# A change to a kernel

A Trainium2 kernel in Tile. Each change is traced through the code before it is run; then its result is given, and at the end why.

## The reference

~~~python
import numpy as np
import jax
import jax.numpy as jnp
def _softmax(x, axis=-1):
    return jax.nn.softmax(x, axis=axis)
def _gelu(x):
    return jax.nn.gelu(x, approximate=True)
def _silu(x):
    return jax.nn.silu(x)
def _sigmoid(x):
    return jax.nn.sigmoid(x)
def _layernorm(x, axis=-1, eps=1e-05):
    m = jnp.mean(x, axis=axis, keepdims=True)
    v = jnp.var(x, axis=axis, keepdims=True)
    return (x - m) / jnp.sqrt(v + eps)
def _scatter_add(tgt, idx, src, axis=0):
    return tgt.at[idx].add(src)
def _segment_sum(src, seg, n):
    return jax.ops.segment_sum(src, seg, n)
kernel_name = 'mk_seq_postln_d1_jaxref_r4_1a40e1'
def setup_inputs(seed: int=0):
    np.random.seed(seed)
    _w = jnp.asarray
    def _L0_attn_setup():
        import jax, jax.numpy as jnp
        import numpy as np
        import math
        B, N, E, D = (4, 2048, 256, 64)
        key = jax.random.key(seed)
        kx, kq, kk, kv, ko = jax.random.split(key, 5)
        x = jax.random.normal(kx, (B, N, E), dtype=jnp.float32)
        wq = jnp.sign(jax.random.normal(kq, (D, E), dtype=jnp.float32)) / math.sqrt(E)
        wk = jnp.sign(jax.random.normal(kk, (D, E), dtype=jnp.float32)) / math.sqrt(E)
        wv = jnp.sign(jax.random.normal(kv, (D, E), dtype=jnp.float32)) / math.sqrt(E)
        wo = jnp.sign(jax.random.normal(ko, (E, D), dtype=jnp.float32)) / math.sqrt(D)
        return {'x': x, 'wq': wq, 'wk': wk, 'wv': wv, 'wo': wo}
    _L0_attn_in = _L0_attn_setup()
    def _L0_ffn_setup():
        import jax, jax.numpy as jnp
        import numpy as np
        D_IN, D_HID = (256, 1024)
        def _ternary(key, shape):
            return jax.random.randint(key, shape, -1, 2).astype(jnp.float32)
        def _tlin(x, w, s):
            return jnp.einsum('bsi,oi->bso', x, w) * s
        key = jax.random.key(seed)
        ks = jax.random.split(key, 12)
        inv = lambda fan: 1.0 / np.sqrt(fan).astype(np.float32)
        return {'x': jax.random.normal(ks[0], (4, 512, D_IN), dtype=jnp.float32), 'w1_w': _ternary(ks[1], (D_HID, D_IN)), 'w1_s': jax.random.uniform(ks[2], (D_HID,), dtype=jnp.float32) * inv(D_IN), 'w2_w': _ternary(ks[3], (D_HID, D_IN)), 'w2_s': jax.random.uniform(ks[4], (D_HID,), dtype=jnp.float32) * inv(D_IN), 'h1_w': _ternary(ks[5], (D_HID, D_HID)), 'h1_s': jax.random.uniform(ks[6], (D_HID,), dtype=jnp.float32) * inv(D_HID), 'h2_w': _ternary(ks[7], (D_HID, D_HID)), 'h2_s': jax.random.uniform(ks[8], (D_HID,), dtype=jnp.float32) * inv(D_HID), 'w3_w': _ternary(ks[9], (D_IN, D_HID)), 'w3_s': jax.random.uniform(ks[10], (D_IN,), dtype=jnp.float32) * inv(D_HID)}
    _L0_ffn_in = _L0_ffn_setup()
    _d = {'L0_attn_x': _L0_attn_in['x'], 'L0_attn_wq': _L0_attn_in['wq'], 'L0_attn_wk': _L0_attn_in['wk'], 'L0_attn_wv': _L0_attn_in['wv'], 'L0_attn_wo': _L0_attn_in['wo'], 'L0_ffn_w1_w': _L0_ffn_in['w1_w'], 'L0_ffn_w1_s': _L0_ffn_in['w1_s'], 'L0_ffn_w2_w': _L0_ffn_in['w2_w'], 'L0_ffn_w2_s': _L0_ffn_in['w2_s'], 'L0_ffn_h1_w': _L0_ffn_in['h1_w'], 'L0_ffn_h1_s': _L0_ffn_in['h1_s'], 'L0_ffn_h2_w': _L0_ffn_in['h2_w'], 'L0_ffn_h2_s': _L0_ffn_in['h2_s'], 'L0_ffn_w3_w': _L0_ffn_in['w3_w'], 'L0_ffn_w3_s': _L0_ffn_in['w3_s']}
    _x0 = _d['L0_attn_x']
    _d['L0_attn_x'] = jax.random.normal(jax.random.fold_in(jax.random.key(seed), 1), (1, 4096, 256), dtype=_x0.dtype)
    del _x0
    return _d
def reference(L0_attn_x, L0_attn_wq, L0_attn_wk, L0_attn_wv, L0_attn_wo, L0_ffn_w1_w, L0_ffn_w1_s, L0_ffn_w2_w, L0_ffn_w2_s, L0_ffn_h1_w, L0_ffn_h1_s, L0_ffn_h2_w, L0_ffn_h2_s, L0_ffn_w3_w, L0_ffn_w3_s):
    def _L0_attn_ref(x, wq, wk, wv, wo):
        import jax, jax.numpy as jnp
        import numpy as np
        import math
        B, N, E, D = (4, 2048, 256, 64)
        Q = jnp.einsum('bne,de->bnd', x, wq)
        K = jnp.einsum('bne,de->bnd', x, wk)
        V = jnp.einsum('bne,de->bnd', x, wv)
        energy = jnp.einsum('bnd,bne->bde', K, V)
        context = jnp.einsum('bnd,bde->bne', Q, energy)
        context = context * jnp.asarray(math.sqrt(3.0 / D), dtype=context.dtype)
        out = jnp.einsum('bnd,ed->bne', context, wo)
        return out
    def _L0_ffn_ref(x, w1_w, w1_s, w2_w, w2_s, h1_w, h1_s, h2_w, h2_s, w3_w, w3_s):
        import jax, jax.numpy as jnp
        import numpy as np
        D_IN, D_HID = (256, 1024)
        def _ternary(key, shape):
            return jax.random.randint(key, shape, -1, 2).astype(jnp.float32)
        def _tlin(x, w, s):
            return jnp.einsum('bsi,oi->bso', x, w) * s
        h = jax.nn.silu(_tlin(x, w1_w, w1_s)) * _tlin(x, w2_w, w2_s)
        h = jax.nn.gelu(_tlin(h, h1_w, h1_s), approximate=False)
        h = jax.nn.gelu(_tlin(h, h2_w, h2_s), approximate=False)
        return _tlin(h, w3_w, w3_s)
    x = L0_attn_x
    x = _layernorm(x + _L0_attn_ref(x, L0_attn_wq, L0_attn_wk, L0_attn_wv, L0_attn_wo), axis=-1)
    x = _layernorm(x + _L0_ffn_ref(x, L0_ffn_w1_w, L0_ffn_w1_s, L0_ffn_w2_w, L0_ffn_w2_s, L0_ffn_h1_w, L0_ffn_h1_s, L0_ffn_h2_w, L0_ffn_h2_s, L0_ffn_w3_w, L0_ffn_w3_s), axis=-1)
    return x
_drawn_inputs = setup_inputs
def setup_inputs(seed=0):
    import zlib
    import numpy as np
    out = dict(_drawn_inputs(seed))
    spreads = {}
    factors = {'L0_ffn_w1_w': 8.0,
     'L0_ffn_w1_s': 8.0,
     'L0_ffn_w2_w': 8.0,
     'L0_ffn_w2_s': 8.0,
     'L0_ffn_h1_w': 8.0,
     'L0_ffn_h1_s': 8.0,
     'L0_ffn_h2_w': 8.0,
     'L0_ffn_h2_s': 8.0,
     'L0_ffn_w3_w': 8.0,
     'L0_ffn_w3_s': 8.0}
    for name, (base, spread) in spreads.items():
        noise = np.random.default_rng([zlib.crc32(name.encode()), seed]).standard_normal(out[name].shape)
        drawn = base * np.exp(spread * noise) if base else spread * noise
        out[name] = jnp.asarray(drawn.astype(out[name].dtype))
    for name, factor in factors.items():
        out[name] = (out[name] * factor).astype(out[name].dtype)
    return out
~~~

## The kernel

This version passes the check below. Parts that the changes do not touch are left out, as marked.

~~~python
import functools
import math
from collections import deque
from contextlib import ExitStack
import concourse.bass as bass
import concourse.tile as tile
from concourse import mybir
from concourse.masks import make_identity
from concourse._compat import with_exitstack
F32 = mybir.dt.float32
FR = mybir.dt.float32r
BF = mybir.dt.bfloat16
I32 = mybir.dt.int32
AF = mybir.ActivationFunctionType
ALU = mybir.AluOpType
AX = mybir.AxisListType
PSUM = bass.MemoryType.PSUM
DRAM = bass.MemoryType.DRAM
P = 128
B = 32
NTOK = 4096
E = 256
D = 64
H = 1024
T = 512
NT = NTOK // T
NP = NT // 2
NS = T // P
KE = E // P
KH = H // P
HK = KH // 2
EPS = 1e-5
WARM = 6
CSCALE = math.sqrt(3.0 / D)
SPREAD = 2.0**5
S1, S2, S3, S4, A11, A12, A22 = range(7)
AGAIN = [getattr(mybir.EngineType, e) for e in ("Activation", "PE", "DVE", "SP")]
@with_exitstack
def block_kernel(ctx: ExitStack, tc: tile.TileContext, a: dict, out: bass.AP):
    nc = tc.nc
    cp = ctx.enter_context(tc.tile_pool(name="const", bufs=1))
    def const(name, shape, dt=F32):
        return cp.tile(shape, dt, tag=name, name=name)
# ... lines 44 to 53 left out
    eps = const("eps", [P, 1])
    m2hi = const("m2hi", [P, E], FR)
    m2lo = const("m2lo", [P, E], FR)
    flag = const("flag", [1, 1], I32)
    def rstd_of(pool, mv, tag, n=NS):
        r = pool.tile([P, NS], F32, tag=f"r{tag}", name=f"r{tag}")
        nc.vector.tensor_scalar(r[:, :n], mv[:, :n, 1], EPS, None, ALU.add)
        nc.gpsimd.tensor_tensor(r[:, :n], r[:, :n], mhalf[:, :n], ALU.pow)
        return r
    fast = ExitStack()
    fast.enter_context(tc.manual_schedule())
    dp = fast.enter_context(tc.tile_pool(name="dram", bufs=1, space=DRAM))
    bp = fast.enter_context(tc.tile_pool(name="banks", bufs=1, space=PSUM))
    wp = fast.enter_context(tc.tile_pool(name="weights", bufs=1))
    p1 = fast.enter_context(tc.tile_pool(name="one", bufs=1))
    p2 = fast.enter_context(tc.tile_pool(name="two", bufs=2))
    p3 = fast.enter_context(tc.tile_pool(name="three", bufs=3))
    bank = [bp.tile([P, T], F32, tag=f"bank{i}", name=f"bank{i}") for i in range(8)]
# ... lines 72 to 75 left out
    def weight(name, shape):
        return wp.tile(shape, FR, tag=name, name=name)
    w1 = weight("w1", [P, KE, H])
    w2 = weight("w2", [P, KE, H])
    w3 = weight("w3", [P, KH, E])
    wq = weight("wq", [P, KE, P])
    stacks = weight("stk", [P, NT, T])
    stk = [stacks[:, t, :] for t in range(NT)]
    fb = [wp.tile([P, HK, T], F32, tag=f"f{i}", name=f"f{i}") for i in range(6)]
    ops = [(weight(f"hi{i}", [P, HK, T]), weight(f"lo{i}", [P, HK, T])) for i in range(3)]
    xT = wp.tile([P, 2, KE, T], F32, tag="xT", name="xT")
    sw = [
        dp.tile([7, 2, P, HK, T // 2], F32, tag=f"sw{i}", name=f"sw{i}") for i in range(2)
    ]
    x2 = {}
    def load_x(t):
        x = p2.tile([P, NS, E], F32, tag="x", name=f"x{t}")
        for g in range(NS // 2):
            c = slice(2 * g, 2 * g + 2)
            nc.sync.dma_start(out=x[:, c, :], in_=a["x"][t][:, c, :])
        return x
    def attention_out(t):
        ps = []
        for g in range(NS // 2):
            po = aux[g].rearrange("p (j e) -> p j e", j=2)
            for j in range(2):
                q = stk[t][:, (2 * g + j) * P : (2 * g + j + 1) * P]
                nc.tensor.matmul(po[:, j, :], q, m2hi, start=True, stop=False)
                nc.tensor.matmul(po[:, j, :], q, m2lo, start=False, stop=True)
            ps.append(po)
        return ps
    def norm_stats(us, mv, s0):
        st = p2.tile([P, 2, 6], F32, tag="bn", name="bn")
        for j, u in enumerate(us):
            nc.vector.bn_stats(st[:, j, :], u)
        for j in range(len(us)):
            nc.vector.bn_aggr(mv[:, s0 + j, :], st[:, j, :])
    def attend_norm(t, x, ps, pool):
        mv = p2.tile([P, NS, 2], F32, tag="mv1", name=f"mv1_{t}")
        y = pool.tile([P, NS, E], F32, tag=f"x2_{t // 2 % 2}", name=f"x2_{t}", bufs=2)
        r = {}
        x2[t] = y
        def add(g, j=slice(0, 2)):
            u = x[:, 2 * g : 2 * g + 2, :][:, j, :]
            nc.vector.tensor_tensor(u, u, ps[g][:, j, :], ALU.add)
        def stats(g):
            norm_stats([x[:, 2 * g + j, :] for j in range(2)], mv, 2 * g)
        def root(g):
            r[g] = rstd_of(p2, mv[:, 2 * g : 2 * g + 2, :], "a", 2)
        def norm(s, engine=nc.vector):
            engine.tensor_scalar(
                y[:, s, :], x[:, s, :], mv[:, s, 0:1],
                r[s // 2][:, s % 2 : s % 2 + 1], ALU.subtract, ALU.mult,
            )
        def norm_on_act(minus):
            for s in range(NS):
                nc.scalar.activation(
                    y[:, s, :], x[:, s, :], AF.Identity, bias=minus[:, s : s + 1], scale=1.0
                )
                nc.scalar.activation(
                    y[:, s, :], y[:, s, :], AF.Identity, scale=r[s // 2][:, s % 2 : s % 2 + 1]
                )
        def minus_mean():
            m = p2.tile([P, NS], F32, tag="mm", name=f"mm{t}")
            nc.vector.tensor_scalar(m, mv[:, :, 0], -1.0, None, ALU.mult)
            return m
        norm.on_act = norm_on_act, minus_mean
        return add, stats, root, norm
    def turn_on_pe(t, slot):
        hi, lo = slot
        j = t % 2
        def turn(s0, s1):
            for k in range(KE):
                for s in range(s0, s1):
                    nc.tensor.transpose(
                        aux[k][:, s * P : (s + 1) * P], x2[t][:, s, k * P : (k + 1) * P], ident
                    )
        def split(s0, s1):
            c = slice(s0 * P, s1 * P)
            for k in range(KE):
                h = hi[:, 2 * j + k, c]
                nc.scalar.copy(h, aux[k][:, c])
                nc.vector.tensor_tensor(
                    lo[:, 2 * j + k, c], aux[k][:, c], h.bitcast(F32), ALU.subtract
                )
        return turn, split
    moves = deque()
    def move_blocks(t, x):
        n = P // B
        for k in range(KE):
            c = xT[:, t % 2, k, :].rearrange("p (s t) -> p s t", s=NS)
            for i in range(n):
                for q in range(n):
                    moves.append(
                        functools.partial(
                            (nc.sync, nc.gpsimd)[len(moves) % 2].dma_start,
                            out=c[i * B : (i + 1) * B, :, q * B : (q + 1) * B],
                            in_=x[q * B : (q + 1) * B, :, k * P + i * B : k * P + (i + 1) * B],
                        )
                    )
    def move(n):
        for _ in range(min(n, len(moves))):
            moves.popleft()()
    taken = [1]
    def next_slot():
        s = ops[taken[0] % 3]
        taken[0] += 1
        return s
    def convert(src):
        hi, lo = next_slot()
        for h in range(2):
            c = slice(2 * h, 2 * h + 2)
            nc.scalar.copy(hi[:, c, :], src[:, c, :])
            nc.vector.tensor_tensor(
                lo[:, c, :], src[:, c, :], hi[:, c, :].bitcast(F32), ALU.subtract
            )
        return hi, lo
    MOVES = 14
    FILL = {2: 2.0, 3: 4.0, 4: 1.5, 5: 3.5}
    PLACE = {A11: (0, 0), A12: (HK, 0), A22: (HK, T)}
    ORDER = [A11, A12, S2, S1, S3, A22, S4]
    wanted = deque((p, layer, m, h) for p in range(NP) for layer in range(2) for m in ORDER for h in range(2))
    held = deque()
    HELD = 5
    def block(layer, m, h):
        k0, o0 = PLACE[m]
        c = slice(o0 + h * T // 2, o0 + (h + 1) * T // 2)
        return a[f"h{layer + 1}"][:, k0 : k0 + HK, c]
    copies = deque((layer, m, h) for layer in range(2) for m in PLACE for h in range(2))
    products = [0]
    COPY = (1, 2, *range(8, 14), *range(15, 19))
    def copy():
        layer, m, h = copies.popleft()
        nc.sync.dma_start(out=sw[layer][m, h], in_=block(layer, m, h))
    def fetch(most=HELD):
        while wanted and len(held) < most:
            p, layer, m, h = wanted.popleft()
            w = p1.tile([P, HK, T // 2], FR, tag="ws", name=f"ws{m}", bufs=HELD)
            if p == 0 and m in PLACE:
                nc.gpsimd.dma_start(out=w, in_=block(layer, m, h))
            else:
                nc.sync.dma_start(out=w.bitcast(F32), in_=sw[layer][m, h])
            held.append(w)
    def product(ps, part, start):
        for h in range(2):
            w = held.popleft()
            for o in range(2):
                for k in range(HK):
                    for i in range(2):
                        nc.tensor.matmul(
                            ps[2 * h + o], w[:, k, o * P : (o + 1) * P], part[i][:, k, :],
                            start=start and k == 0 and i == 0, stop=k == HK - 1 and i == 1,
                            skip_group_check=True,
                        )
        fetch()
        products[0] += 1
        if products[0] in COPY:
            copy()
        move(MOVES)
    def plus(dst, u, v, op=ALU.add, engine=nc.vector):
        engine.tensor_tensor(dst, u, v, op)
    background = deque()
    owed = [0.0]
    checks_due = [0]
    for_act = deque()
    def fill(us):
        if checks_due[0] > 0:
            checks_due[0] -= 1
            check_job()
            if not isinstance(us, list):
                us -= 1.4
        if isinstance(us, list):
# ... lines 248 to 251 left out
        while background and owed[0] > 0:
            cost, job = background.popleft()
            owed[0] -= cost
            job()
        if not background:
            owed[0] = 0.0
    def square_layer(xb, first, sc, tail, spare, ahead=None):
        ba, bb, bc, bd, b5, b6 = xb
        def gelu(dst, src, o):
            nc.scalar.activation(dst, src, AF.Gelu, scale=sc[:, o : o + 1])
        def both(h):
            c = slice(2 * h, 2 * h + 2)
            plus(ba[:, c], bb[:, c], ba[:, c], ALU.subtract)
            plus(b5[:, c], bd[:, c], ba[:, c], ALU.subtract)
        def c11(o):
            plus(b6[:, o], b6[:, o], be[o])
            gelu(b6[:, o], b6[:, o], o)
        def c22(o):
            plus(bb[:, o], bb[:, o], be[o])
            gelu(bb[:, o], bb[:, o], HK + o)
        def c12(o):
            plus(ba[:, o], ba[:, o], be[o])
            gelu(ba[:, o], ba[:, o], o)
        both(0)
        product(al, first[0], True)
        tail()
        both(1)
        t2 = convert(b5)
        for h in range(2):
            c = slice(2 * h, 2 * h + 2)
            plus(bb[:, c], bd[:, c], bb[:, c], ALU.subtract)
        for o in range(HK):
            nc.scalar.copy(b6[:, o], al[o])
        product(be, first[1], True)
        t1 = convert(ba)
        for h in range(2):
            c = slice(2 * h, 2 * h + 2)
            plus(bc[:, c], bc[:, c], b5[:, c], ALU.subtract)
        for o in range(HK):
            c11(o)
        product(al, t2, False)
        t3 = convert(bb)
        fill(spare[2])
        for o in range(HK):
            nc.scalar.copy(ba[:, o], al[o])
        product(be, t1, True)
        t4 = convert(bc)
        fill(spare[3])
        if for_act:
            for_act.popleft()()
        product(al, t3, False)
        x22 = convert(bd)
        fill(spare[4])
        for o in range(HK):
            nc.scalar.copy(bb[:, o], al[o])
        if for_act:
            for_act.popleft()()
        for o in range(HK):
            c22(o)
        product(al, t4, False)
        n1 = convert(b6)
        fill(spare[5])
        for o in range(HK):
            gelu(b5[:, o], al[o], HK + o)
        product(be, x22, False)
        n2 = convert(b5)
        if ahead:
            ahead(bb)
        for o in range(3):
            c12(o)
        return (b6, ba, b5, bb, bc, bd), (n1, n2), functools.partial(c12, 3)
    att = ExitStack()
    q1 = att.enter_context(tc.tile_pool(name="att1", bufs=1))
    q2 = att.enter_context(tc.tile_pool(name="att2", bufs=2))
    wkv = q1.tile([P, KE, P], F32, tag="wkv", name="wkv")
    wo = q1.tile([D, E], F32, tag="wo", name="wo")
    es = q1.tile([D, 2, D], F32, tag="es", name="es")
    warm = q1.tile([P, T], BF, tag="warm", name="warm")
    nc.vector.memset(warm, 0.0)
    zero = q1.tile([P, P], FR, tag="zero", name="zero")
    nc.vector.tensor_copy(zero, warm[:, :P])
    nc.scalar.dma_start(out=wkv, in_=a["wkv"])
    xt = [fb[t // 2][:, 2 * (t % 2) : 2 * (t % 2) + 2, :] for t in range(NT)]
    last = {}
    for t in range(NT):
        for c in (slice(0, T // 2), slice(T // 2, T)) if t == 0 else (slice(0, T),):
            queue = nc.scalar if t == 1 else nc.sync
            last[t] = queue.dma_start(out=xt[t][:, :, c], in_=a["xt"][t][:, :, c])
    make_identity(nc, ident)
    nc.gpsimd.memset(mhalf, -0.5)
    nc.gpsimd.memset(ones, 1.0)
    nc.gpsimd.memset(row, 1.0)
    nc.gpsimd.memset(eps, EPS)
    nc.scalar.activation(once, mhalf[:, :1], AF.Silu)
    nc.scalar.dma_start(out=wo, in_=a["wo"])
    def raw_blocks(layer, k, raw, queue=nc.sync):
        w = a[f"h{layer + 1}"]
        for j in range(2):
            d = queue.dma_start(
                out=raw[:, 2 * j : 2 * j + 2, :].rearrange("p b o -> p (b o)"),
                in_=w[:, k + j * HK, :],
            )
        return d
    def sums(layer, k, raw):
        a11, a21, a12, a22 = (raw[:, i, :].bitcast(F32) for i in range(4))
        if layer == 0 and k < 2:
            so = [
                p1.tile([P, HK, T // 2], FR, tag="ws", name=f"so{layer}", bufs=HELD)
                .rearrange("p k o -> p (k o)").rearrange("p (m o) -> p m o", m=2)
                for _ in range(2)
            ]
        else:
            so = [
                p1.tile([P, 2, T], FR, tag="so", name=f"so{layer}", bufs=2) for _ in range(2)
            ]
        v = [s[:, i, :] for s in so for i in range(2)]
        def store(i):
            nc.gpsimd.dma_start(
                out=sw[layer][2 * i : 2 * i + 2, :, :, k, :].rearrange("m h p o -> p m h o"),
                in_=so[i].bitcast(F32).rearrange("p m (h o) -> p m h o", h=2),
            )
        def first():
            plus(v[0], a21, a22)
            plus(v[1], v[0].bitcast(F32), a11, ALU.subtract)
            store(0)
        def second():
            plus(v[2], a11, a21, ALU.subtract)
            plus(v[3], a12, v[1].bitcast(F32), ALU.subtract)
            store(1)
        return first, second
    xTr = xT.rearrange("p j k t -> p (j k) t")
    raws = fb[4], fb[5], xTr, fb[3]
    xs = {}
    last["raw0"] = raw_blocks(0, 0, raws[0])
    last["raw1"] = raw_blocks(0, 1, raws[1])
    for name, dst in (("s1", s1), ("s2", s2)):
        nc.sync.dma_start(out=dst, in_=a[name])
    xs[0] = load_x(0)
    def after(name, dst, t):
        tc.add_manual_dep(
            nc.gpsimd.dma_start(out=dst, in_=a[name]).ins, last[t].ins.name,
            mybir.DependencyInfo(mybir.DependencyClass.Sync, mybir.DependencyReason.DATA),
            reason="after what is needed first",
        )
    after("wq", wq, 4)
    after("w1", w1, "raw1")
    nc.gpsimd.dma_start(out=w2, in_=a["w2"])
    xs[1] = load_x(1)
    for name, dst in (("hs1", hs1), ("hs2", hs2)):
        nc.sync.dma_start(out=dst, in_=a[name])
    nc.sync.dma_start(out=s3, in_=a["s3"].partition_broadcast(P))
    last["raw2"] = raw_blocks(0, 2, raws[2])
    turn_of_acc = [5]
    def acc():
        turn_of_acc[0] += 1
        return bank[(turn_of_acc[0] - 1) % 6]
    pw = acc()
    for _ in range(WARM):
        nc.tensor.matmul(pw, warm[:, :P], warm, start=True, stop=True)
    for _ in range(WARM):
        nc.tensor.matmul(pw[:, :P], zero, zero, start=True, stop=True)
    pe = aux[0][:, :D]
    xh, xl, kv, pq = {}, {}, {}, {}
    def keys_values(t):
        x = xt[t]
        hi, lo = ops[t % 6 // 2]
        c = slice(2 * (t % 2), 2 * (t % 2) + 2)
        xh[t], xl[t] = hi[:, c, :], lo[:, c, :]
        pk = acc().rearrange("p (s c) -> p s c", s=NS)
        for s in range(NS):
            for k in range(KE):
                nc.tensor.matmul(
                    pk[:, s, :], x[:, k, s * P : (s + 1) * P], wkv[:, k, :],
                    start=(k == 0), stop=(k == KE - 1),
                )
        kv[t] = q2.tile([P, NS, P], F32, tag="kv", name=f"kv{t}")
        nc.scalar.copy(xh[t], x)
        nc.scalar.copy(kv[t], pk)
        nc.vector.tensor_tensor(xl[t], x, xh[t].bitcast(F32), ALU.subtract)
    def energy(t):
        for s in range(NS):
            nc.tensor.matmul(
                pe[:D], kv[t][:, s, :D], kv[t][:, s, D:P],
                start=(t == 0 and s == 0), stop=(t == NT - 1 and s == NS - 1),
            )
    def queries(t, ks=range(KE)):
        if t not in pq:
            pq[t] = acc()
        for k in ks:
            for i, part in enumerate((xh[t], xl[t])):
                nc.tensor.matmul(
                    pq[t], wq[:, k, :], part[:, k, :],
                    start=(k == 0 and i == 0), stop=(k == KE - 1 and i == 1),
                )
    qf = {}
    def stack(t):
        nc.scalar.copy(stk[t], pq[t])
        if t < DIRECT or t >= LATE:
            nc.vector.tensor_tensor(
                stk[t][D:P], pq[t][D:P], stk[t][D:P].bitcast(F32), ALU.subtract
            )
        else:
            if t % 2 or not qf:
                two = p1.tile([P, 2, T], F32, tag="so", name=f"qf{t}", bufs=2)
                qf.update({t + i: two[:, i, :] for i in range(2)})
            nc.scalar.copy(qf[t][D:P], pq[t][D:P])
    def stack_lo(t):
        nc.vector.tensor_tensor(
            stk[t][D:P], qf[t][D:P], stk[t][D:P].bitcast(F32), ALU.subtract
        )
    EARLY = 2
    DIRECT = 3
    LATE = 6
    for t in range(NT):
        keys_values(t)
        if t > 0:
            energy(t - 1)
        if NT - 1 - EARLY <= t < NT - 1:
            queries(t - NT + 1 + EARLY)
            stack(t - NT + 1 + EARLY)
        if t >= NT - 4:
            if t % 2 == 0:
                early = sums(0, t // 2 - 2, raws[t // 2 - 2])
            early[t % 2]()
    queries(2, (0,))
    energy(NT - 1)
    for j in range(2):
        nc.scalar.mul(es[:, j, :], pe[:D, :], CSCALE)
    queries(2, (1,))
    pm = aux[1][:, :E]
    nc.tensor.matmul(pm, es.rearrange("e c d -> e (c d)"), wo, start=True, stop=True)
    nc.scalar.copy(m2hi, pm)
    nc.vector.tensor_tensor(m2lo, pm, m2hi.bitcast(F32), ALU.subtract)
    stack(2)
    queries(3)
    po = attention_out(0)
    stack(3)
    for t in range(4, NT):
        queries(t)
        if t < LATE:
            stack(t)
    add, stats, root, norm = attend_norm(0, xs[0], po, p2)
    for j in range(2):
        add(0, j)
    stats(0)
    root(0)
    for j in range(2):
        add(1, j)
    norm(0)
    norm(1)
    stats(1)
    root(1)
    slot = next_slot()
    turn, split = turn_on_pe(0, slot)
    turn(0, 2)
    split(0, 2)
    norm(2)
    norm(3)
    for t in range(LATE, NT):
        stack(t)
    def gate_products(ps, w, o, slot, j, c=slice(0, T)):
        for k in range(KE):
            for i, part in enumerate(slot):
                nc.tensor.matmul(
                    ps[:, c], w[:, k, o * P : (o + 1) * P], part[:, 2 * j + k, c],
                    start=(k == 0 and i == 0), stop=(k == KE - 1 and i == 1),
                )
    def gate(i, xb):
        j, o = divmod(i, KH)
        pa, pb = ring[i % 3]
        g = xb[2 * (o // HK) + j][:, o % HK]
        nc.scalar.activation(g, pa, AF.Silu, scale=s1[:, o : o + 1])
        nc.vector.scalar_tensor_tensor(g, pb, s2[:, o : o + 1], g, ALU.mult, ALU.mult)
    steps = {}
    xb = (fb[0], fb[1], fb[2], fb[3], fb[4], fb[5])
    for o in range(3):
        for ps, w in zip(ring[o], (w1, w2)):
            gate_products(ps, w, o, slot, 0, slice(0, T // 2))
        if o == 1:
            turn(2, 4)
            split(2, 4)
            for t in range(3, LATE):
                stack_lo(t)
    for o in range(3):
        for ps, w in zip(ring[o], (w1, w2)):
            gate_products(ps, w, o, slot, 0, slice(T // 2, T))
    att.close()
    late = fast.enter_context(tc.tile_pool(name="late", bufs=2))
    po = attention_out(1)
    add, stats, root, norm = attend_norm(1, xs[1], po, p2)
    raw_blocks(0, 3, raws[3])
    nc.gpsimd.dma_start(out=w3, in_=a["w3"])
    gate(0, xb)
    gate(1, xb)
    add(0)
    gate(2, xb)
    add(1)
    for g in range(2):
        stats(g)
        root(g)
    turn, split = turn_on_pe(1, slot)
    for i in range(3, 2 * KH):
        for ps, w in zip(ring[i % 3], (w1, w2)):
            gate_products(ps, w, i % KH, slot, i // KH)
        gate(i, xb)
        if i == 3:
            for s in range(NS):
                norm(s)
        if i == 5:
            turn(0, 4)
            split(0, 4)
        if i in (11, 14):
            t = 2 + i // 14
            steps[t] = attend_norm(t, xs[t], attention_out(t), late)
            steps[t][0](0)
            steps[t][0](1)
        if i == 4:
            first = [convert(xb[0])]
        if i == 8:
            first.append(convert(xb[2]))
        if i in (6, 7, 9, 10):
            if i in (6, 9):
                later = sums(0, i // 3, raws[i // 3])
            later[i % 3]()
        if i == 7:
            raw_blocks(1, 0, xTr, nc.gpsimd)
            xs[2] = load_x(2)
            xs[3] = load_x(3)
        if i in (4, 14):
            fetch(4 if i == 4 else HELD)
        if i == 14:
            raw_blocks(1, 1, stacks[:, 0:4, :], nc.gpsimd)
    later_raws = xTr, stacks[:, 0:4, :]
    def second_sums(k):
        both = []
        def begin():
            both.extend(sums(1, k, later_raws[k % 2]))
            both[0]()
        def end():
            both[1]()
            if k + 2 < HK:
                raw_blocks(1, k + 2, later_raws[k % 2], nc.gpsimd)
        return [(1.4, begin), (1.4, end)]
    CH = 1024
    checks = [(a["wq"], wq, KE * P)] + [
        (a[n], w, w.shape[1] * w.shape[2]) for n, w in (("w1", w1), ("w2", w2), ("w3", w3))
    ]
    pieces = [
# ... lines 600 to 602 left out
    ND = len(pieces) + 4
    differ = p1.tile([P, ND], F32, tag="differ", name="differ")
    mag = p1.tile([P, 2], F32, tag="mag", name="mag")
    mag3 = p1.tile([P, 2, 2], F32, tag="mag3", name="mag3")
    magr = p1.tile([P, 2, 2], FR, tag="magr", name="magr")
    def stage(i):
        src, w, c, n = pieces[i]
        st = p1.tile([P, CH], F32, tag="so", name="stage", bufs=2)
        nc.gpsimd.dma_start(out=st[:, :n], in_=src.rearrange("p k o -> p (k o)")[:, c : c + n])
        return st
    def compare(i, st):
        src, w, c, n = pieces[i]
        if w is not None:
            nc.vector.scalar_tensor_tensor(
                st[:, :n], st[:, :n], 0.0,
# ... lines 618 to 623 left out
        if c == 0:
            nc.vector.tensor_reduce(m, st, AX.X, ALU.max, apply_absolute_value=True)
            nc.vector.tensor_scalar(mag3[:, layer, 0:1], m, 1.0, None, ALU.mult)
            nc.vector.tensor_scalar(mag3[:, layer, 1:2], m, 3.0, None, ALU.mult)
# ... lines 628 to 631 left out
            )
        sg = stacks[:, 0:2, :].rearrange("p t q -> p (t q)")
        nc.scalar.sign(sg, st)
        nc.vector.scalar_tensor_tensor(
            st, sg.bitcast(F32), m, st, ALU.mult, ALU.not_equal, accum_out=differ[:, i : i + 1]
        )
    mvo = p1.tile([P, NT * NS, 2], F32, tag="mvo", name="mvo")
    def last_products(i, part, s):
        ps = (al, be)[i // 2][s]
        k0 = (0, HK, HK, 0)[i]
        for k in range(HK):
            for q in range(2):
                nc.tensor.matmul(
                    ps[:, :E], part[q][:, k, s * P : (s + 1) * P], w3[:, k0 + k, :],
                    start=i % 2 == 0 and k == 0 and q == 0,
                    stop=i % 2 == 1 and k == HK - 1 and q == 1, skip_group_check=True,
                )
    def scaled(t, s):
        ps = (al, be)[t % 2][s]
        d = p2.tile([P, E], F32, tag="d", name=f"d{t}", bufs=4)
        nc.vector.tensor_tensor(d, ps[:, :E], s3, ALU.mult)
        return d
    def take(t, s, engine=nc.gpsimd):
        y = x2[t]
        engine.tensor_tensor(y[:, s, :], y[:, s, :], scaled(t, s), ALU.add)
    def out_norm(t):
        y = x2[t]
        r = {}
        def root(ss):
            norm_stats([y[:, s, :] for s in ss], mvo[:, t * NS : (t + 1) * NS, :], ss[0])
            rs = rstd_of(
                p3, mvo[:, t * NS + ss[0] : t * NS + ss[-1] + 1, :], "o", len(ss)
            )
            r.update({s: rs[:, i : i + 1] for i, s in enumerate(ss)})
        def norm(s, engine=nc.vector):
            engine.tensor_scalar(
                y[:, s, :], y[:, s, :], mvo[:, t * NS + s, 0:1], r[s],
                ALU.subtract, ALU.mult,
            )
        def store(s0, s1, queue=nc.sync):
            queue.dma_start(out=out[t][:, s0:s1, :], in_=y[:, s0:s1, :])
        return root, norm, store
    def end_jobs(t, engine=nc.gpsimd, queue=nc.gpsimd):
        root, norm, store = out_norm(t)
        def half(s):
            root([s, s + 1])
            for i in (s, s + 1):
                norm(i, engine)
            if s:
                store(0, NS, queue)
        return [(1.3, functools.partial(half, s)) for s in (0, 2)]
    def attend_jobs(t, on_act=False):
        add, stats, root, norm = steps[t]
        def half(g):
            stats(g)
            root(g)
            if on_act:
                if g:
                    norms, minus = norm.on_act
                    for_act.append(functools.partial(norms, minus()))
                return
            for s in (2 * g, 2 * g + 1):
                norm(s, nc.gpsimd)
        def turn(s):
            for i in (s, s + 1):
                nc.vector.transpose(xs[t][:, i, :], x2[t][:, i, :])
            if s:
                move_blocks(t, xs[t])
                if on_act:
                    move(len(moves))
# ... lines 702 to 706 left out
    def next_check():
        i = next_check.done
        if len(staged) == 2 or (staged and staged[-1][0] == len(pieces) - 1):
            compare(*staged.popleft())
        if next_check.done < len(pieces):
            staged.append((i, stage(i)))
            next_check.done += 1
    next_check.done = 0
    check_job = next_check
    most = p1.tile([P, 4], F32, tag="most", name="most")
    low, high, fine, some = (most[:, i : i + 1] for i in range(4))
    ok = p1.tile([P, NT * NS], F32, tag="ok", name="ok")
    def bounds(step):
        if step == 0:
            nc.vector.tensor_reduce(some, mvo[:, : (NT - 2) * NS, 1], AX.X, ALU.max)
        if step == 1:
            nc.tensor.transpose(aux[0][:1, :P], some, ident)
            nc.vector.tensor_reduce(most[:1, 3:4], aux[0][:1, :P], AX.X, ALU.max)
        if step == 2:
            nc.tensor.matmul(aux[1][:, :1], row, most[:1, 3:4], start=True, stop=True)
            nc.vector.tensor_scalar(low, aux[1][:, :1], 1.0 / SPREAD, None, ALU.mult)
            nc.vector.tensor_scalar(high, aux[1][:, :1], SPREAD, None, ALU.mult)
        if step == 3:
            assert next_check.done == len(pieces) and not staged
            nc.vector.tensor_reduce(some, differ, AX.X, ALU.add)
            nc.vector.tensor_scalar(fine, some, 0.0, None, ALU.is_le)
            n = (NT - 2) * NS
            within(ok[:, :n], mvo[:, :n, 1], fine)
    def within(dst, var, so_far):
        nc.vector.tensor_scalar(dst, var, low, so_far, ALU.is_ge, ALU.mult)
        nc.vector.scalar_tensor_tensor(dst, var, high, dst, ALU.is_le, ALU.mult)
    called = [0]
    def ask(n):
        n = min(n, len(pieces) + 2 - called[0])
        checks_due[0] += n
        called[0] += n
    made = {}
    def ahead(src):
        hi, lo = made[2] = stacks[:, :HK, :], stacks[:, HK:, :]
        for h in range(2):
            c = slice(2 * h, 2 * h + 2)
            nc.scalar.copy(hi[:, c, :], src[:, c, :])
            nc.gpsimd.tensor_tensor(
                lo[:, c, :], src[:, c, :], hi[:, c, :].bitcast(F32), ALU.subtract
            )
    for p in range(NP):
        ta, tb = 2 * p, 2 * p + 1
        if p > 0:
            first = []
            ask(1)
            for i in range(2 * KH):
                for ps, w in zip(ring[i % 3], (w1, w2)):
                    gate_products(ps, w, i % KH, slot, i // KH)
                if i == 0:
# ... lines 761 to 768 left out
                if i in (4, 8):
                    first.append(convert(xb[0 if i == 4 else 2]))
                if p + 1 < NP and i in (6, 11):
                    t = ta + 2 + int(i == 11)
                    steps[t] = attend_norm(
                        t, xs[t], attention_out(t), (p2, late)[(p + 1) % 2]
                    )
                    steps[t][0](0)
# ... lines 777 to 782 left out
        if p + 1 < NP:
            (a0, a1), (a2, a3) = attend_jobs(ta + 2, p == 0)
            (b0, b1), (b2, b3) = attend_jobs(tb + 2, p == 0)
            if p == 0:
# ... lines 787 to 789 left out
                ]
            else:
                background.extend((a0, a1, b0, b1, a2, a3, b2, b3))
        tail = lambda: None
        for layer, sc in enumerate((hs1, hs2)):
            if p + layer > 0:
                ask(4 if p else 1)
            if p == NP - 1 and layer == 1:
                background.append((1.4, functools.partial(bounds, 3)))
            xb, first, tail = square_layer(
                xb, first, sc, tail, spare[layer],
                ahead if p == NP - 1 and layer == 1 else None,
            )
        while background:
# ... lines 804 to 824 left out
        if p + 2 < NP:
            xs[ta + 4] = load_x(ta + 4)
            xs[tb + 4] = load_x(tb + 4)
        slot = made[4]
        xb = (xb[4], xb[5], xb[0], xb[2], xb[3], xb[1])
        background.extend(end_jobs(ta))
        background.extend(end_jobs(tb))
    def minus_mean(t, ss):
        nm = p3.tile([P, 2], F32, tag="minus", name="minus")
        n = t * NS + ss[0]
        nc.vector.tensor_scalar(
            nm[:, : len(ss)], mvo[:, n : n + len(ss), 0], -1.0, None, ALU.mult
        )
        return [nm[:, i : i + 1] for i in range(len(ss))]
    def norm_on_act(t, s, minus, r):
        y = x2[t][:, s, :]
        nc.scalar.activation(y, y, AF.Identity, bias=minus, scale=1.0)
        nc.scalar.activation(y, y, AF.Identity, scale=r)
    def statistics(t, ss):
        norm_stats([x2[t][:, s, :] for s in ss], mvo[:, t * NS : (t + 1) * NS, :], ss[0])
    def roots(t, ss):
        rs = rstd_of(p3, mvo[:, t * NS + ss[0] : t * NS + ss[-1] + 1, :], "o", len(ss))
        return [(m, rs[:, i : i + 1]) for i, m in enumerate(minus_mean(t, ss))]
    def root_on_act(t, s):
        var, r, e = (p3.tile([P, 1], F32, tag=n, name=n) for n in ("var", "rr", "re"))
        mv = mvo[:, t * NS + s, 1:2]
        nc.scalar.activation(r, mv, AF.Sqrt, bias=eps)
        nc.vector.tensor_scalar(var, mv, EPS, None, ALU.add)
        return r, [
            functools.partial(nc.vector.reciprocal, r, r),
            functools.partial(nc.vector.scalar_tensor_tensor, e, r, var, r, ALU.mult, ALU.mult),
            functools.partial(nc.vector.tensor_scalar, e, e, -0.5, 1.5, ALU.mult, ALU.add),
            functools.partial(nc.vector.tensor_tensor, r, r, e, ALU.mult),
        ]
    def store(t, s0, s1):
        nc.sync.dma_start(out=out[t][:, s0:s1, :], in_=x2[t][:, s0:s1, :])
    g, v = nc.gpsimd, nc.vector
    for s in range(NS):
        for i in range(2):
# ... lines 864 to 897 left out
    store(tb, 0, 2)
    n = (NT - 1) * NS
    y, u = x2[tb][:, 2, :], x2[tb][:, 3, :]
    statistics(tb, [2])
# ... lines 902 to 908 left out
    st = p2.tile([P, 2, 6], F32, tag="bn", name="bn")
# ... lines 910 to 920 left out
    pf = bank[7][:1, :1]
    nc.tensor.matmul(pf, some, ones, start=True, stop=True)
    steps3[2]()
    steps3[3]()
    nc.vector.tensor_scalar(flag, pf, float(P), None, ALU.is_lt)
    nc.vector.tensor_scalar(u, u, mvo[:, n + 3, 0:1], r, ALU.subtract, ALU.mult)
    store(tb, 3, 4)
    differs = nc.values_load(
        flag, engines=AGAIN, min_val=0, max_val=1,
        skip_runtime_bounds_check_because="0 or 1: a comparison's result",
    )
    fast.close()
    with tc.If(differs > 0, label="again"):
        general(tc, a, out, locals())
def general(tc, a, out, c):
    nc = tc.nc
    with (
        tc.tile_pool(name="gw", bufs=1) as wp,
        tc.tile_pool(name="gp", bufs=2) as p2,
        tc.tile_pool(name="gacc", bufs=6, space=PSUM) as acc,
        tc.tile_pool(name="gaux", bufs=2, space=PSUM) as aux,
    ):
        def weight(name):
            w = wp.tile(list(a[name].shape), F32, tag=f"g{name}", name=f"g{name}")
            nc.sync.dma_start(out=w, in_=a[name])
            return w
        wq, w1, w2, h1, h2, w3 = (weight(n) for n in ("wq", "w1", "w2", "h1", "h2", "w3"))
        m2 = wp.tile([P, E], F32, tag="gm2", name="gm2")
        nc.vector.tensor_tensor(
            m2, c["m2hi"].bitcast(F32), c["m2lo"].bitcast(F32), ALU.add
        )
        def layer_norm(dst, u):
            mv = p2.tile([P, 1, 2], F32, tag="gmv", name="gmv")
            st = p2.tile([P, 6], F32, tag="gbn", name="gbn")
            nc.vector.bn_stats(st, u)
            nc.vector.bn_aggr(mv[:, 0, :], st)
            var = p2.tile([P, 1], F32, tag="gvar", name="gvar")
            r = p2.tile([P, 1], F32, tag="gr", name="gr")
            e = p2.tile([P, 1], F32, tag="ge", name="ge")
# ... lines 960 to 966 left out
            nc.vector.tensor_scalar(
                dst, u, mv[:, 0, 0:1], r[:, 0:1], ALU.subtract, ALU.mult
            )
        def products(w, o, src, nk):
            ps = acc.tile([P, T], F32, tag="acc", name="gps")
            for k in range(nk):
                nc.tensor.matmul(
                    ps, w[:, k, o * P : (o + 1) * P], src[:, k, :],
                    start=(k == 0), stop=(k == nk - 1),
                )
            return ps
        def gelu_layer(src, w, sc):
            h = p2.tile([P, KH, T], F32, tag="gh", name="gh")
            for o in range(KH):
                ps = products(w, o, src, KH)
                nc.scalar.activation(h[:, o, :], ps, AF.Gelu, scale=sc[:, o : o + 1])
            return h
        for t in range(NT):
            xt = p2.tile([P, KE, T], F32, tag="gxt", name="gxt")
            x = p2.tile([P, NS, E], F32, tag="gx", name="gx", bufs=1)
            nc.sync.dma_start(out=xt, in_=a["xt"][t])
            nc.sync.dma_start(out=x, in_=a["x"][t])
            q = p2.tile([D, T], F32, tag="gq", name="gq", bufs=1)
            pq = products(wq, 0, xt, KE)
            nc.scalar.copy(q, pq[:D])
            xT = p2.tile([P, KE, T], F32, tag="gxT", name="gxT", bufs=1)
            for s in range(NS):
                po = aux.tile([P, E], F32, tag="aux", name="gpo")
# ... lines 995 to 999 left out
                for k in range(KE):
                    pt = aux.tile([P, P], F32, tag="aux", name="gpt")
                    nc.tensor.transpose(pt, x[:, s, k * P : (k + 1) * P], c["ident"])
                    nc.vector.tensor_copy(xT[:, k, s * P : (s + 1) * P], pt)
            h = p2.tile([P, KH, T], F32, tag="gh", name="gh")
            for o in range(KH):
                pa = products(w1, o, xT, KE)
                pb = products(w2, o, xT, KE)
                g = p2.tile([P, T], F32, tag="gg", name="gg")
# ... lines 1009 to 1014 left out
            y = p2.tile([P, NS, E], F32, tag="gy", name="gy", bufs=1)
            for s in range(NS):
                ps = acc.tile([P, E], F32, tag="acc", name="gpy")
# ... lines 1018 to 1026 left out
def _chunks(w):
    o, i = w.shape
    return w.T.reshape(i // P, P, o).transpose(1, 0, 2)
def kernel(**inputs):
# ... lines 1031 to 1035 left out
    wq, wk, wv, wo = (v[f"attn_w{c}"] for c in "qkvo")
# ... lines 1037 to 1055 left out
    for name, arr in arrays.items():
        arr = np.ascontiguousarray(arr)
        given[f"in_{name}"] = arr
        args[name] = nc.dram_tensor(
            f"in_{name}", arr.shape, mybir.dt.from_np(arr.dtype), kind="ExternalInput"
        ).ap()
    out = nc.dram_tensor("out", (NT, P, NS, E), F32, kind="ExternalOutput").ap()
# ... lines 1063 to 1068 left out
~~~

## The check

Each version is built for the chip and then run in the instruction-level simulator with its race detector on. The run must end, and the outputs must be finite and agree with the reference within bounds. A version can fail by a data race, a semaphore race, a deadlock, NaN or inf, wrong values, a read of memory that it has not written, or a refusal by the build. The simulator fills memory that was never written with NaN and refuses most reads of bytes that still belong to an earlier tile. Tile gives a tile its slot at its first write; tiles of one tag take their slots in the order in which the code first writes them, while other ready work may be reordered; a deadlock over slots is found when the kernel is built.

## Change 1, to the kernel above

~~~diff
--- before.py
+++ after.py
@@ -328,15 +328,12 @@
     es = q1.tile([D, 2, D], F32, tag="es", name="es")
     warm = q1.tile([P, T], BF, tag="warm", name="warm")
     nc.vector.memset(warm, 0.0)
-    zero = q1.tile([P, P], FR, tag="zero", name="zero")
-    nc.vector.tensor_copy(zero, warm[:, :P])
     nc.scalar.dma_start(out=wkv, in_=a["wkv"])
     xt = [fb[t // 2][:, 2 * (t % 2) : 2 * (t % 2) + 2, :] for t in range(NT)]
     last = {}
     for t in range(NT):
         for c in (slice(0, T // 2), slice(T // 2, T)) if t == 0 else (slice(0, T),):
-            queue = nc.scalar if t == 1 else nc.sync
-            last[t] = queue.dma_start(out=xt[t][:, :, c], in_=a["xt"][t][:, :, c])
+            last[t] = nc.sync.dma_start(out=xt[t][:, :, c], in_=a["xt"][t][:, :, c])
     make_identity(nc, ident)
     nc.gpsimd.memset(mhalf, -0.5)
     nc.gpsimd.memset(ones, 1.0)
@@ -383,24 +380,26 @@
     raws = fb[4], fb[5], xTr, fb[3]
     xs = {}
     last["raw0"] = raw_blocks(0, 0, raws[0])
-    last["raw1"] = raw_blocks(0, 1, raws[1])
+    raw_blocks(0, 1, raws[1])
+    xs[0] = load_x(0)
     for name, dst in (("s1", s1), ("s2", s2)):
         nc.sync.dma_start(out=dst, in_=a[name])
-    xs[0] = load_x(0)
     def after(name, dst, t):
+        d = nc.gpsimd.dma_start(out=dst, in_=a[name])
         tc.add_manual_dep(
-            nc.gpsimd.dma_start(out=dst, in_=a[name]).ins, last[t].ins.name,
+            d.ins, last[t].ins.name,
             mybir.DependencyInfo(mybir.DependencyClass.Sync, mybir.DependencyReason.DATA),
             reason="after what is needed first",
         )
-    after("wq", wq, 4)
-    after("w1", w1, "raw1")
-    nc.gpsimd.dma_start(out=w2, in_=a["w2"])
+        return d
+    after("wq", wq, 2)
+    after("w1", w1, "raw0")
+    last["w2"] = nc.gpsimd.dma_start(out=w2, in_=a["w2"])
     xs[1] = load_x(1)
     for name, dst in (("hs1", hs1), ("hs2", hs2)):
         nc.sync.dma_start(out=dst, in_=a[name])
     nc.sync.dma_start(out=s3, in_=a["s3"].partition_broadcast(P))
-    last["raw2"] = raw_blocks(0, 2, raws[2])
+    raw_blocks(0, 2, raws[2])
     turn_of_acc = [5]
     def acc():
         turn_of_acc[0] += 1
@@ -408,15 +407,14 @@
     pw = acc()
     for _ in range(WARM):
         nc.tensor.matmul(pw, warm[:, :P], warm, start=True, stop=True)
-    for _ in range(WARM):
-        nc.tensor.matmul(pw[:, :P], zero, zero, start=True, stop=True)
     pe = aux[0][:, :D]
     xh, xl, kv, pq = {}, {}, {}, {}
+    home = [
+        p1.tile([P, 2, T], F32, tag=tag, name=f"kv_{tag}", bufs=bufs)
+        for tag, bufs in (("ws", HELD), ("so", 2), ("so", 2))
+    ]
     def keys_values(t):
         x = xt[t]
-        hi, lo = ops[t % 6 // 2]
-        c = slice(2 * (t % 2), 2 * (t % 2) + 2)
-        xh[t], xl[t] = hi[:, c, :], lo[:, c, :]
         pk = acc().rearrange("p (s c) -> p s c", s=NS)
         for s in range(NS):
             for k in range(KE):
@@ -424,10 +422,17 @@
                     pk[:, s, :], x[:, k, s * P : (s + 1) * P], wkv[:, k, :],
                     start=(k == 0), stop=(k == KE - 1),
                 )
-        kv[t] = q2.tile([P, NS, P], F32, tag="kv", name=f"kv{t}")
-        nc.scalar.copy(xh[t], x)
+        if t < 2:
+            kv[t] = q2.tile([P, NS, P], F32, tag="kv", name=f"kv{t}")
+        else:
+            kv[t] = home[t // 2 - 1][:, t % 2, :].rearrange("p (s c) -> p s c", s=NS)
         nc.scalar.copy(kv[t], pk)
-        nc.vector.tensor_tensor(xl[t], x, xh[t].bitcast(F32), ALU.subtract)
+    def halves(t):
+        hi, lo = ops[t % 6 // 2]
+        c = slice(2 * (t % 2), 2 * (t % 2) + 2)
+        xh[t], xl[t] = hi[:, c, :], lo[:, c, :]
+        nc.scalar.copy(xh[t], xt[t])
+        nc.vector.tensor_tensor(xl[t], xt[t], xh[t].bitcast(F32), ALU.subtract)
     def energy(t):
         for s in range(NS):
             nc.tensor.matmul(
@@ -459,34 +464,34 @@
         nc.vector.tensor_tensor(
             stk[t][D:P], qf[t][D:P], stk[t][D:P].bitcast(F32), ALU.subtract
         )
-    EARLY = 2
     DIRECT = 3
     LATE = 6
     for t in range(NT):
         keys_values(t)
-        if t > 0:
-            energy(t - 1)
-        if NT - 1 - EARLY <= t < NT - 1:
-            queries(t - NT + 1 + EARLY)
-            stack(t - NT + 1 + EARLY)
-        if t >= NT - 4:
-            if t % 2 == 0:
-                early = sums(0, t // 2 - 2, raws[t // 2 - 2])
-            early[t % 2]()
-    queries(2, (0,))
-    energy(NT - 1)
+        if t < 6:
+            halves(t)
+    early = [*sums(0, 0, raws[0]), *sums(0, 1, raws[1])]
+    early[0]()
+    queries(0)
+    stack(0)
+    halves(6)
+    early[1]()
+    for t in range(NT):
+        energy(t)
+    early[2]()
     for j in range(2):
         nc.scalar.mul(es[:, j, :], pe[:D, :], CSCALE)
-    queries(2, (1,))
+    queries(1)
+    stack(1)
+    halves(7)
     pm = aux[1][:, :E]
     nc.tensor.matmul(pm, es.rearrange("e c d -> e (c d)"), wo, start=True, stop=True)
     nc.scalar.copy(m2hi, pm)
     nc.vector.tensor_tensor(m2lo, pm, m2hi.bitcast(F32), ALU.subtract)
+    queries(2)
     stack(2)
-    queries(3)
     po = attention_out(0)
-    stack(3)
-    for t in range(4, NT):
+    for t in range(3, NT):
         queries(t)
         if t < LATE:
             stack(t)
~~~

### Trace

1. Hunks in order.
 - Hunk 1 drops `zero` (pool `att1`) with its `tensor_copy`, and puts every `xt[t]` load on `nc.sync`.
 - Hunk 2 drops `last["raw1"]` and `last["raw2"]`, moves `xs[0] = load_x(0)` ahead of s1/s2, makes `after` return its DMA, and changes keys to `after("wq", wq, 2)` and `after("w1", w1, "raw0")`.
 - Hunk 3 drops the `zero` matmuls and adds `home`: one tile of tag `ws`, two of tag `so`.
 - Hunk 4 sends `kv[t]` for t>=2 into `home` and moves the hi/lo split into `halves(t)`.
 - Hunk 5 drops the per-trip `energy`, `queries` and `sums`; a straight sequence with `early = [*sums(0, 0, raws[0]), *sums(0, 1, raws[1])]` replaces them.

2. Hunk 1. Does anything still read `zero`? Its printed reader was `nc.tensor.matmul(pw[:, :P], zero, zero, ...)`, removed in hunk 3. `warm` still has its memset before the matmuls. The `xt` loads write separate slices of fb[0] to fb[3]; only the queue differs. Closed by the removal of both uses together.

3. Hunk 2. Do the keys exist? `last[2]` is set in the xt loop, and `last["raw0"]` is set just above `after`. Each added dependency goes from a gpsimd DMA to an earlier sync DMA, and neither of those sync loads waits on wq or w1, so no cycle appears. `last["w2"]` has no printed reader.

4. Hunk 3, slots. A `ws` tile is [P, HK, T//2] at 4 bytes: 4*256*4 = 4096 bytes per partition. `home[0]` is [P, 2, T]: 2*512*4 = 4096. The `so` tiles are also 4096. No tag grows. First writes of `ws`: `home[0]` at keys_values(2), then the tiles of sums(0,0) and sums(0,1), up to four. That is 1+4 = 5 = HELD, so none of them needs a release. First writes of `so`: home[1] at t=4, home[2] at t=6, then `qf` at stack(3) and stack(5). Can stack(3) wait for ever? The home tiles are released after `energy(4)` to `energy(7)`, which PE gets before queries(3). Those need only the kv copies, queued on ACT ahead of stack(3). No cycle.

5. Hunk 4, indices. For t=2, `home[0][:, 0, :]`; t=3, `home[0][:, 1, :]`; t=7, `home[2][:, 1, :]`. The rearranged 512 columns give [P, 4, 128], matching pk. The copy reads PSUM and writes fp32 SBUF on ScalarE, which is legal. kv[0] and kv[1] occupy both buffers of the `kv` tag and no third one is asked for, so delaying all energies is safe there.

6. `halves` slots. halves(0..5) fill ops[0], ops[1], ops[2], two tiles each. halves(6) uses `ops[t % 6 // 2]` = ops[0], columns 0:2, the bytes of xh[0]/xl[0]. Does it overwrite an operand still wanted? `queries(0)` is traced earlier and Tile orders the later write behind that read. halves(7) takes columns 2:4, xh[1]'s bytes, after `queries(1)`. queries(6) and queries(7) come later and read the new data. `next_slot` first returns ops[1], whose readers queries(2) and queries(3) are also earlier in the code. Closed.

7. PSUM. `acc()` gives pw bank 5, the keys banks 0,1,2,3,4,5,0,1, then pq[0] to pq[7] banks 2,3,4,5,0,1,2,3. pq[6] reuses bank 2 after stack(0) and pq[7] bank 3 after stack(1), both traced earlier. `pe` in aux[0] opens at t=0, s=0 and closes at t=7, s=3, with nothing printed writing aux[0] between. `es` reads it before `attention_out(0)` writes aux[0]. Closed.

8. Raw buffers. raws[0] = fb[4] and raws[1] = fb[5] are apart from the xt tiles in fb[0..3]. raws[3] = fb[3] is loaded only after attention_out(1), after halves(6) and halves(7) have read it in code order. Closed.

9. Hunk 5, the sums. `sums` returns `first, second`, so `early` has four entries: 0 = first of k=0, 1 = second of k=0, 2 = first of k=1, 3 = second of k=1. The old loop ran t=4: early[0]; t=5: early[1]; t=6: new pair, early[0]; t=7: early[1]. That was four calls. The new text has `early[0]()`, `early[1]()` and `early[2]()`. Is entry 3 called elsewhere? The hunk header says 34 new lines and the 34 shown contain only these three. `early` was a pair in the old kernel, so no unchanged, unprinted line could have used index 3. The later gate loop uses its own `later = sums(0, i // 3, raws[i // 3])`: i=6 and 7 for k=2, i=9 and 10 for k=3. Entry 3 is never called.

10. What goes missing. `second` for layer 0, k=1 would write v[2] and v[3] and run `store(1)`, to `sw[layer][2 * i : 2 * i + 2, :, :, k, :]` = sw[0][2:4, :, :, 1, :]. Indices 2 and 3 are S3 and S4. Could another line fill them? `copy()` writes only `m in PLACE`, that is A11, A12 and A22 (4, 5, 6). `second_sums` writes layer 1 only. So both halves of S3 and S4 at k=1 in sw[0] have no writer.

11. Who reads them? `ORDER = [A11, A12, S2, S1, S3, A22, S4]`. For p=0, layer 0, S3 is not in PLACE, so `fetch` takes `nc.sync.dma_start(out=w.bitcast(F32), in_=sw[layer][m, h])` over all of [P, HK, T//2], k=1 included. The five-deep queue reaches S3, items 8 and 9, during the first square layer. `product` then uses `w[:, k, ...]` for k = 0..3 as a stationary operand, so the unwritten k=1 block would enter an accumulated sum. It recurs for every p.

12. Could a zero or a stale good value hide it? `sw` comes from `dp.tile`, a DRAM tile, and unwritten memory is NaN-filled. The first touch is a DMA read of never-written DRAM; a NaN in the product would be the same fault seen later.

13. Weighing. Slots, banks, the `home` reuse and the `halves` overwrites close. The uncalled `early[3]` is certain on every schedule, and its first effect is the fetch of S3 reading bytes no instruction wrote. The forecast is a read of never-written memory, with NaN on the way as the nearest alternative label.

Verdict before the run: it reads memory that it has not written, or goes out of bounds (chance of passing: 2 in 100).

### Result

The version produced NaN or inf.

~~~text
NonfiniteError: sw0_117 has 32768 nan elements, 25%
~~~

## Trying a fix

Steps 9 to 11 found it: `early[3]` is never called. A fetch of `sw[0]` has 128*4*256 = 131072 elements; its k=1 quarter, 32768, is the message's count and 25%, in `sw0_117`. The missing call must come before the fetches; after `attention_out(0)` keeps the new order.

~~~diff
--- before.py
+++ after.py
@@ -492,4 +492,5 @@
     stack(2)
     po = attention_out(0)
+    early[3]()
     for t in range(3, NT):
         queries(t)
~~~

The call writes v[2] and v[3] from fb[5], still holding the raw blocks, and stores S3 and S4 at k=1 before any fetch is traced. Its `ws` tile is the fifth after `home[0]` and three others, so it needs no release. VectorE waits there only for the raw load and earlier sums. What remains is a fault hidden behind the NaN, in the delayed energies or the `home` tiles; the slots and banks recount cleanly, so passing is likely. Chance of passing: 88 in 100.

The patched version passed the check.

The pass confirms that the missing job was the whole fault in the check; the patched version was not run on a chip. The patch cures it and gives up no part of the change, though its exact position was not tested alone. The cause's "must come before the fetches" is too wide. The first four fetches are A11 and A12, which `fetch` reads from `block(layer, m, h)` at p = 0; the job has to precede the S3 fetch, and also the first write of `b6` in the first square layer, because `b6` is then fb[5], which holds the raw blocks that the job reads.

## Why change 1 failed

A job held in a list does its writes only if some line calls it, and an order kept by tile dependencies cannot supply a write that is missing. `sums` returns `first, second`, so each k needs two calls. Before the change, `early[t % 2]()` on the trips t = 4 to 7 made all four.

A chip (not run) would be harmed: the fast path would multiply by whatever those DRAM bytes held. Whether `general` would always replace the result rests partly on left-out lines.

The trace in hindsight. The forecast was right about the failure and its cause, but its label was not: the verdict named a read of unwritten memory, and the run reported NaN, which step 13 had kept as the nearest alternative. Step 9 decided the cause; steps 10 and 11 carried the gap to S3 and S4 and to their reader, and the result settles step 12.

The pass of the patched version bears out the clean findings of steps 4 to 8: the build found no slot deadlock, and with the banks, the `home` tiles and the `halves` overwrites left as they were the outputs agreed with the reference. Step 7 rests partly on the left-out definition of `aux`.

To carry over. When a loop that called deferred jobs is unrolled into a list, count the calls against the list's length. For each job not called, find the buffer region it alone writes and the later read of it.
